# A change to a kernel

A Trainium2 kernel in raw Bass. Each change is traced through the code before it is run; then its result is given, and at the end why.

## The inputs

The reference program's inputs, by name, type and shape:

~~~text
x: float32 [6250, 512]
src: int32 [100000]
dst: int32 [100000]
node_vec1: float32 [6250, 1]
L0_gnn_W1: float32 [512, 8]
L0_gnn_b1: float32 [8]
L0_gnn_gamma: float32 [8]
L0_gnn_beta: float32 [8]
L0_gnn_W2: float32 [8, 512]
L0_gnn_b2: float32 [512]
L0_ffn_w_gate: float32 [1408, 512]
L0_ffn_w_up: float32 [1408, 512]
L0_ffn_w_down: float32 [512, 1408]
L1_gnn_alpha: float32 []
L1_gnn_W: float32 [512, 512]
L1_gnn_b: float32 [512]
L1_ffn_switch_w: float32 [16, 512]
L1_ffn_switch_b: float32 [16]
L1_ffn_expert_w: float32 [16, 512, 512]
L1_ffn_expert_b: float32 [16, 512]
~~~

## The kernel

This version passes the check below. Parts that the changes do not touch are left out, as marked.

~~~python
import concourse.bass as bass
from concourse import mybir
from contextlib import ExitStack
F32 = mybir.dt.float32
F32R = mybir.dt.float32r
BF16 = mybir.dt.bfloat16
F16 = mybir.dt.float16
I32 = mybir.dt.int32
I16 = mybir.dt.int16
U32 = mybir.dt.uint32
ALU = mybir.AluOpType
ACT = mybir.ActivationFunctionType
AX = mybir.AxisListType.X
ds = bass.ds
P = 128
N = 6250
D = 512
DK = D // P
# ... lines 19 to 25 left out
U = 20
# ... lines 27 to 67 left out
NX = 16
# ... lines 69 to 76 left out
class Steps:
    def __init__(self, eng, sem):
        self.eng, self.sem, self.n, self.i, self.per = eng, sem, 0, None, 0
# ... lines 80 to 84 left out
    def step(self, ins):
        ins.then_inc(self.sem, 1)
        if self.i is None:
            self.n += 1
            self.eng.wait_ge(self.sem, self.n)
        else:
            self.k += 1
            self.eng.wait_ge(self.sem, self.i * self.per + (self.start + self.k))
def bc(ap, shape):
    return ap.to_broadcast(list(shape))
def wait_alone(eng, sem, value, fence):
    eng.wait_ge(sem, value)
# ... lines 97 to 116 left out
    both = eng.value_load(ranges[0:1, ds(t, 1)], min_val=UNITS, max_val=(CU + 1) * UNITS + C - 1)
# ... lines 118 to 122 left out
def build_unit(nc, dve, c0, units, units_done, dstT, first, numbers, rel, onehot, msg, rest, mstage, split, related, ready, used, msg_ready):
    with dve.Fori(0, units) as b:
# ... lines 125 to 129 left out
        nc.vector.tensor_copy(hi, msg[:, at, :]).then_inc(split, 1)
        dve.wait_ge(split, n * 3 + 1)
        nc.vector.tensor_tensor(rest[:], msg[:, at, :], hi, ALU.subtract).then_inc(split, 1)
        dve.wait_ge(split, n * 3 + 2)
        nc.vector.tensor_copy(mid, rest[:]).then_inc(split, 1)
        dve.wait_ge(split, n * 3 + 3)
# ... lines 136 to 146 left out
    both = nc.s_assert_within(eng.snap(ahead), UNITS, (CU + 1) * UNITS + C - 1, skip_runtime_bounds_check_because="checked when it was loaded")
# ... lines 148 to 165 left out
def stage_units_beside(nc, act, t, ahead, units_done, room, ranges, msg, mstage, staged, used, msg_ready):
    c0, units = range_loaded(nc, act, ahead)
    act.reg_mov(room, 1)
    with act.Fori(0, units) as b:
# ... lines 170 to 172 left out
        nc.scalar.copy(mstage[:], msg[:, chunk_at(nc, c0, b, 0, U), :]).then_inc(staged, 1)
# ... lines 174 to 202 left out
        last = nc.tensor.matmul(acc[j * HX:(j + 1) * HX, :], zerob[:], identb[:], start=False, stop=True)
    return last
GROUPS = ((0, 1, 2, 3), (4, 5, 6))
# ... lines 206 to 272 left out
class Part:
    def __init__(self, gate=nothing, up=nothing, low=nothing, down=nothing, prepare=nothing, build=nothing, sums=nothing, layer1=nothing,
# ... lines 275 to 278 left out
        self.prepare = prepare
        self.build, self.sums, self.layer1 = build, sums, layer1
        self.stats, self.scale, self.norm, self.turn = stats, scale, norm, turn
# ... lines 282 to 288 stand in the diff
        def pb(ctx, name, shape, dt):
            return ctx.enter_context(nc.psum_tensor(name, shape, dt))
        stage_sems = []
        def sem(name):
            stage_sems.append(nc.alloc_semaphore(name=name))
            return stage_sems[-1]
# ... lines 295 to 311 left out
        ident = sb(whole, "ident", [P, P], F32)
# ... lines 313 to 328 left out
        s = {n: sem("a_" + n) for n in (
            "ext_out const cleared src_in dst_in w1_in stats xn xT_ps xT h_ps h_used "
            "dve lists_f lists_ps lists_used lo_hi ol oh hist_used hist "
            "span var std degs degs_std span_ps spanr row_ps ranges lows highs numbers pool hid1 stored ".split())}
        x_in = [[sem(f"a_x_in{j}_{k}") for k in range(G)] for j in range(2)]
        with ExitStack() as ctx:
# ... lines 335 to 358 left out
            var = sb(ctx, "var", [P, 2, G], F32)
# ... lines 360 to 363 left out
            rs = sb(ctx, "rs", [P, 2, G, 2], F32)
            xT = sb(ctx, "xT", [P, 2, D], F32)
# ... lines 366 to 375 left out
            pT = [pb(ctx, f"pT{i}", [P, D], F32) for i in range(2)]
# ... lines 377 to 384 left out
            def _(sp):
# ... lines 386 to 394 left out
                def load(i, k):
                    if i >= 2:
                        sp.wait_ge(s["xT_ps"], (i - 2) * G + k + 1)
# ... lines 398 to 418 left out
            def _(pool):
# ... lines 420 to 434 left out
                nc.gpsimd.memset(dstT[:, C:DX], FAR).then_inc(s["const"], 1)
# ... lines 436 to 438 left out
            def _(dve):
# ... lines 440 to 445 left out
                def variance(i):
# ... lines 447 to 452 left out
                    dve.sem_inc(s["var"], 1)
                def scales(i):
                    dve.wait_ge(s["std"], i + 1)
# ... lines 456 to 522 left out
                dve.wait_ge(s["const"], 1)
# ... lines 524 to 569 left out
            def _(act):
                def std(i):
                    act.wait_ge(s["var"], i + 1)
                    nc.scalar.activation(rs[:, i % 2, :, 0], var[:, i % 2], ACT.Sqrt).then_inc(s["std"], 1)
                def norm(i, k):
                    act.wait_ge(s["stats"], i + 1)
                    nc.scalar.activation(xt[:, i % 2, k, :], xt[:, i % 2, k, :], ACT.Identity,
                                         bias=rs[:, i % 2, k, 1:2], scale=rs[:, i % 2, k, 0:1]).then_inc(s["xn"], 1)
                std(0)
                for i in range(G):
# ... lines 580 to 582 left out
                    for k in range(G):
                        T = i * G + k
                        act.wait_ge(s["xT_ps"], T + 1)
                        if T >= 2:
                            act.wait_ge(s["h_ps"], T - 1)
                        nc.scalar.copy(xT[:, T % 2, :], pT[T % 2][:]).then_inc(s["xT"], 1)
# ... lines 589 to 595 left out
                    nc.scalar.copy(h1[:, i * G:(i + 1) * G, :].rearrange("p a b -> p (a b)"), hidden_at(i)).then_inc(s["h_used"], 1)
# ... lines 597 to 599 left out
            def _(pe):
                pe.wait_ge(s["const"], 1)
# ... lines 602 to 613 left out
                def spans():
                    pe.wait_ge(s["span"], 1)
                    pe.wait_ge(s["lists_used"], 4)
                    nc.tensor.transpose(pL[0][0:2 * NT, 0:EP], span[:].rearrange("p a b -> p (a b)"),
                                        ident[0:EP, 0:EP]).then_inc(s["span_ps"], 1)
                def span_row():
                    pe.wait_ge(s["spanr"], 1)
                    nc.tensor.transpose(pL[1][0:1, 0:2 * NT], spanr[:], ident[0:2 * NT, 0:2 * NT]).then_inc(s["row_ps"], 1)
                first = {1: lambda: turn_list(2), 2: lambda: turn_list(3), 4: spans, 6: span_row}
                def turn(i, k):
                    T = i * G + k
                    pe.wait_ge(s["xn"], T + 1)
                    if T >= 2:
                        pe.wait_ge(s["xT"], T - 1)
                    for c in range(DK):
                        last = nc.tensor.transpose(pT[T % 2][:, c * P:(c + 1) * P], xt[:, i % 2, k, c * P:(c + 1) * P], ident[:])
                    last.then_inc(s["xT_ps"], 1)
                def layer1(i, k):
# ... lines 632 to 636 left out
                    pe.wait_ge(s["xT"], T + 1)
# ... lines 638 to 662 left out
        onehot = sb(ffn, "onehot", [P, U, P], BF16)
        mstage = sb(ffn, "mstage", [P, U, H3], BF16)
        next_stage()
        s = {n: sem("b_" + n) for n in (
            "numbered lanes ext_in fence small_in wq ps hi lo_done dve msg onehot used agg agg_used var std hid2 stored "
            "tail picked d_wq d_ps d_hi d_lo d_out evens odds blanked besides prod reduced parts far numbers related staged fetched".split())}
        w_in = [sem(f"b_w_in{j}") for j in range(2)]
        wd_in = sem("b_wd_in")
        lo_in = [sem(f"b_lo_in{j}") for j in range(LB)]
        hi_in = [sem(f"b_hi_in{j}") for j in range(LB)]
        landed = [sem(f"b_landed{h}") for h in range(2)]
        with ExitStack() as ctx:
# ... lines 675 to 679 left out
            var = sb(ctx, "bvar", [P, NT], F32)
# ... lines 681 to 712 left out
            pW = pb(ctx, "pW", [P, 2, DK, P], F32)
# ... lines 714 to 726 left out
            def _(sp):
# ... lines 728 to 734 left out
                def wide(q):
# ... lines 736 to 738 left out
                    sp.dma_start(wraw[:, q % 2, :, :].rearrange("p a b -> p (a b)"), w[q // 2 * P:(q // 2 + 1) * P, :]).then_inc(w_in[q % 2], 16)
# ... lines 740 to 1012 left out
            def _(pe):
# ... lines 1014 to 1064 left out
                for t in range(NT):
                    j = t % 2
                    pe.wait_ge(s["agg_used"], t + 1)
                    sum_rows(nc, pe, t, ahead, units_done, ranges, mstages[j], identb, zerob, pW[:, j, 0, 0:H3], pairs[j],
                             s["onehot"], s["staged"], s["used"]).then_inc(s["agg"], 1)
        next_stage()
        s = {n: sem("c_" + n) for n in (
# ... lines 1072 to 1074 left out
        landed = [sem(f"c_landed{h}") for h in range(2)]
        lo_in = [sem(f"c_lo_in{j}") for j in range(LC)]
        hi_in = [sem(f"c_hi_in{j}") for j in range(LC)]
        x_in = [sem(f"c_x_in{k}") for k in range(G)]
        x2_out = [sem(f"c_x2_out{k}") for k in range(G)]
        row_out = [sem(f"c_row_out{j}") for j in range(2)]
        wd_in = [sem(f"c_wd_in{j}") for j in range(2)]
        with ExitStack() as ctx:
# ... lines 1083 to 1087 left out
            xT = [sb(turned, f"xT{g}", [P, 2, DK, len(ks) * P], F32R) for g, ks in enumerate(GROUPS)]
# ... lines 1089 to 1120 left out
            var = part("variance", 2, 4)
            rs = part("scale and bias", 2, 4, 2)
# ... lines 1123 to 1166 left out
            def _(sp):
# ... lines 1168 to 1182 left out
                for j in range(COLS):
                    for m in range(3):
                        at = j * HX + m * H
                        sp.dma_start(w2b[at:at + H, :], W2).then_inc(s["small_in"], 16)
                for m in range(3):
                    sp.dma_start(w2b[H3 + m:H3 + m + 1, :], b2.rearrange("(a n) -> a n", a=1)).then_inc(s["small_in"], 16)
                for g in range(LC, MC):
                    low(g)
                sp.dma_start(nv[:, 0:NT - 1], node_vec[0:full, :].rearrange("(t p) a -> p (t a)", p=P)).then_inc(s["small_in"], 16)
                sp.dma_start(nv[0:LAST, NT - 1:NT], node_vec[full:N, :]).then_inc(s["small_in"], 16)
# ... lines 1193 to 1214 left out
            def _(pe):
# ... lines 1216 to 1236 left out
                pe.wait_ge(s["small_in"], SMALL_IN)
                units_done = tally(pe, "units_done2")
                def sums(i, k, j):
# ... lines 1240 to 1244 left out
                    elif j == 0:
                        wait_alone(pe, s["xT_lo"], T + 1, s["fence_pe"])
                    else:
                        wait_alone(pe, s["aggT"], T, s["fence_pe"])
                    sum_columns(nc, pe, T, units_done, ranges, own_rows[:, j, :], mstage, identb, zerob, sums_at(i, k), pairs,
                                s["onehot"], s["used"]).then_inc(s["agg"], 1)
                def layer1(i, k, j):
# ... lines 1252 to 1258 left out
                    nc.tensor.matmul(layer_at(i, k), aggT[:, j, :], w2b[:], start=True, stop=True).then_inc(s["conv"], 1)
                def turn(i, k, j):
                    T = i * G + k
                    wait_alone(pe, s["xn"], T + 1, s["fence_pe"])
                    if not opens(i, k):
                        wait_alone(pe, s["xT_lo"], T + 1, s["fence_pe"])
# ... lines 1265 to 1267 left out
                    last.then_inc(s["xT_ps"], 1)
# ... lines 1269 to 1278 left out
                def gate(i, g, f):
                    step = steps_before(i, g, f)
                    if f == 0:
                        wait_alone(pe, s["xT_lo"], i * G + (GROUPS[g][-1] + 2), s["fence_pe"])
# ... lines 1283 to 1307 left out
            def _(act):
# ... lines 1309 to 1325 left out
                def sums(i, k, j):
                    T = i * G + k
                    act.wait_ge(s["agg"], T + 1)
                    before_tile(act, "conv", i, k - j, 1)
                    nc.scalar.copy(aggT[:, j, :], sums_at(i, k)).then_inc(s["aggT"], 1)
                def layer1(i, k, j):
                    T = i * G + k
                    act.wait_ge(s["conv"], T + 1)
# ... lines 1334 to 1338 left out
                def scale(i, g):
                    n = len(GROUPS[g])
                    act.wait_ge(s["var"], i * 2 + (g + 1))
                    nc.scalar.activation(rs[:, 0, 0:n, 0], var[:, 0, 0:n], ACT.Sqrt).then_inc(s["std"], 1)
                def norm(i, k, j):
                    T, g = i * G + k, int(k >= 4)
                    act.wait_ge(s["rs"], i * 2 + (g + 1))
                    if j >= 2:
                        act.wait_ge(s["xT_ps"], T - 1)
                    nc.scalar.activation(xn[:, j % 2, :], xr[:, k, :], ACT.Identity, bias=rs[:, 0, j, 1:2],
                                         scale=rs[:, 0, j, 0:1]).then_inc(s["xn"], 1)
                def turn(i, k, j):
                    T, g = i * G + k, int(k >= 4)
                    act.wait_ge(s["xT_ps"], T + 1)
                    nc.scalar.copy(xT[g][:, 0, :, j * P:(j + 1) * P], turn_at(i, k)).then_inc(s["xT_hi"], 1)
# ... lines 1354 to 1358 left out
                def up(i, g, f):
# ... lines 1360 to 1368 left out
                    nc.scalar.copy(hT[:, slot, 0, 0:n], sil[:, 0:n]).then_inc(s["h_hi"], 1)
                def scale_rows(i, g):
                    n = len(GROUPS[g])
                    act.wait_ge(s["var2"], i * 2 + (g + 1))
                    nc.scalar.activation(rs[:, 1, 0:n, 0], var[:, 1, 0:n], ACT.Sqrt).then_inc(s["std2"], 1)
                def rows(i, k, j):
# ... lines 1375 to 1379 left out
                    nc.scalar.activation(xn[:, j % 2, :], xr[:, k, :], ACT.Identity, bias=rs[:, 1, j, 1:2],
                                         scale=rs[:, 1, j, 0:1]).then_inc(s["xn2"], 1)
                    act.wait_ge(s["xn2"], T + 1)
                    nc.scalar.copy(pair[:, k % 2, 0, :], xn[:, j % 2, :]).then_inc(s["row_hi"], 1)
# ... lines 1384 to 1386 left out
            def _(dve):
# ... lines 1388 to 1424 left out
                    build_unit(nc, dve, *at_tile.pop(0), units_done, dstT, first_id[:], numbers, rel, pairs, msg, mrest, mstage, s["split"], s["related"], s["onehot"], s["used"], s["msg"])
                    own.step(nc.vector.tensor_scalar_add(first_id[:], first_id[:], float(P)))
                def layer1(i, k, j):
                    T = i * G + k
                    if isinstance(i, int) and i == 0:
                        dve.wait_ge(s["small_in"], SMALL_IN)
# ... lines 1431 to 1451 left out
                def stats(i, g):
                    dve.wait_ge(s["x1"], i * G + (GROUPS[g][-1] + 1))
                    dve.wait_ge(s["xT_lo"], i * G + (GROUPS[g][0] + 1))
                    stats_of(g, 0, s["var"])
                def scale(i, g):
                    dve.wait_ge(s["std"], i * 2 + (g + 1))
                    scales_of(g, 0, s["rs"])
                def turn(i, k, j):
                    T, g = i * G + k, int(k >= 4)
                    dve.wait_ge(s["xT_hi"], T + 1)
                    nc.vector.tensor_tensor(xT[g][:, 1, :, j * P:(j + 1) * P], turn_at(i, k),
                                            xT[g][:, 0, :, j * P:(j + 1) * P].bitcast(F32), ALU.subtract).then_inc(s["xT_lo"], 1)
# ... lines 1464 to 1490 left out
                def scale_rows(i, g):
# ... lines 1492 to 1494 left out
                    own.step(nc.vector.tensor_copy(rsn[:, :, ds(i * G + GROUPS[g][0], n)], rs[:, 1, 0:n, :].rearrange("p n a -> p a n")))
# ... lines 1496 to 1502 left out
                                      leave=lambda: own.end(G - 2)))
        ffn.close()
        convs.close()
# ... lines 1506 to 1517 stand in the diff
        e_out = [sem(f"e_out{m}") for m in range(ET)]
        route = whole.enter_context(ExitStack())
        index = sb(route, "index", [P, 2, NX * ET], I32)
        with ExitStack() as ctx:
# ... lines 1522 to 1528 left out
            we = sb(ctx, "we", [P, 2, DK, D], F32)
            weT = sb(ctx, "weT", [P, 2, 2, DK, D], F32R)
# ... lines 1531 to 1533 left out
            xe = sb(ctx, "xe", [P, 2, D], F32)
            erT = sb(ctx, "erT", [P, 2, 2, DK, P], F32R)
            ye = sb(ctx, "ye", [P, ET, D], F32)
# ... lines 1537 to 1543 stand in the diff
            third_one = sb(ctx, "third_one", [3, 3], F32)
            blank = sb(ctx, "blank", [P, 1], F32)
            alp = sb(ctx, "alp", [P, 1], F32)
# ... lines 1547 to 1557 stand in the diff
            var = sb(ctx, "dvar", [P, G], F32)
            rs_two = sb(ctx, "drs", [P, 2, 2, G], F32)
            nw = sb(ctx, "dnw", [P, G], F32)
            lg = sb(ctx, "lg", [P, G, NX], F32)
            ex = sb(ctx, "ex", [P, G, NX], F32)
            other = sb(ctx, "other", [P, G, NX], F32)
            top = sb(ctx, "top", [P, G], F32)
            rt = sb(ctx, "rt", [P, G], F32)
            oh16 = sb(ctx, "oh16", [P, G, NX], F32)
            oh16b = sb(ctx, "oh16b", [P, G, NX], BF16)
            base = sb(ctx, "base", [P, G + 1, NX], F32)
            w16 = sb(ctx, "w16", [P, G, NX], F32)
# ... lines 1570 to 1574 left out
            names = sb(ctx, "names", [P, G, 2, NX * ET], BF16)
            table = sb(ctx, "table", [P, 2, NX * ET], F32)
            sums_banks = ExitStack()
            pV = pb(sums_banks, "pV", [P, 2, D], F32)
            pT = pb(sums_banks, "pT3", [P, DK, P], F32)
            pX = pb(sums_banks, "pX3", [P, DK, P], F32)
# ... lines 1581 to 1587 stand in the diff
            ids = pb(ctx, "ids", [P, 512], F32)[:, 0:P]
            pC, pM = pS[:, 0:2 * G * NX], pS[:, 2 * G * NX:2 * G * NX + 2 * NX * ET]
            block = ctx.enter_context(nc.Block())
# ... lines 1591 to 1632 left out
            def plan(**step):
                def table(places):
                    return {place: [(k, step[n]) for n, k in names if n in step] for place, names in places.items()}
                early = table({
# ... lines 1637 to 1640 left out
                    (3, 1): (("logits", 0), ("turn", 1), ("norm", 2)),
# ... lines 1642 to 1665 left out
            def turned_rows(i, k):
                if isinstance(i, int) and i == G - 1 and k % 2 == 1:
                    return pT, aT[:, 1]
                return pX, xfT[:]
            sizes = [min(P, CAP - j * P) for j in range(ET)]
            experts = [(e * ET + m, e, m, sizes[m]) for e in range(NX) for m in range(ET)]
            @block.gpsimd
            def _(pool):
# ... lines 1674 to 1680 left out
                nc.gpsimd.affine_select(out=tri[:, 0, :], in_=tri[:, 0, :], compare_op=ALU.is_ge, fill=0.0,
                                        base=0, pattern=[[1, P]], channel_multiplier=-1).then_inc(s["const"], 1)
# ... lines 1683 to 1710 left out
                for f, e, m, n in experts:
                    pool.wait_ge(es["y"], f + 1)
                    nc.gpsimd.indirect_dma_start(out, bass.IndirectOffsetOnAxis(ap=index[0:n, 1, f:f + 1], axis=0), ye[0:n, m, :], None,
                                                 bounds_check=N - 1, oob_is_err=False).then_inc(e_out[m], 16)
                    if e + 2 < NX:
                        gather(e + 2, m)
                for m in range(ET):
# ... lines 1718 to 1727 stand in the diff
                    wait_alone(sp, s["x3"], T + (FREE - 1), s["fence_sp"])
                    sp.dma_start(res[:, third_of(k), :], x2_rows[ds(T * P, P), :]).then_inc(s["loads"], 16)
                    wait_alone(sp, s["loads"], T * 16 + 16, s["loaded"])
                def keep(i, k):
                    T = i * G + k
                    wait_alone(sp, s["x3"], T + (1 + FREE), s["fence_sp"])
# ... lines 1734 to 1736 left out
                def place(i, _):
                    wait_alone(sp, s["placed"], i + 1, s["fence_sp"])
# ... lines 1739 to 1745 left out
                        wait_alone(sp, o_out[k], i * 16, s["fence_sp"])
                    sp.dma_start(out[ds(T * P, rows_), :], agg[0:rows_, ds(T, 1), :].rearrange("p a b -> p (a b)")).then_inc(o_out[k], 16)
                sp.wait_ge(s["bg3"], 1)
# ... lines 1749 to 1755 stand in the diff
                keep(G - 1, G - 4)
                finish(G - 3, G - 2)
                keep(G - 1, G - 3)
# ... lines 1759 to 1769 left out
                    finish(G - 2, k)
                place(G - 1, None)
                sp.wait_ge(er_in[0][ET - 1], 16)
# ... lines 1773 to 1796 stand in the diff
                    pe.sem_inc(s[n], FREE)
                pe.sem_inc(s["mm_done"], 3)
                nc.tensor.matmul(pV[:, 1, :], ident[:], agg[:, 0, :], start=True, stop=True).then_inc(s["mm_done"], 1)
# ... lines 1800 to 1803 left out
                def loaded(register, top_):
                    return nc.s_assert_within(pe.snap(register), 1, top_, skip_runtime_bounds_check_because="checked when it was loaded")
                load_ahead(ahead_tile, tile_units(pe, 0))
                load_ahead(ahead_unit, unit(pe, 0))
                def sums(i, k):
                    T = i * G + k
                    with pe.Fori(0, loaded(ahead_tile, CN)):
                        u = count(pe, at_unit, CN - 2)
                        pair = loaded(ahead_unit, FIRST * FIRST * RING)
# ... lines 1813 to 1833 left out
                def turn_sums(i, k):
                    T = i * G + k
                    wait_alone(pe, s["scaled"], T + 1, s["fence_pe"])
                    wait_alone(pe, s["aT"], T + FREE, s["fence_pe"])
                    for c in range(DK):
                        last = nc.tensor.transpose(pT[:, c, :], scaled[:, k % 2, c * P:(c + 1) * P], ident[:])
                    last.then_inc(s["aT_ps"], 1)
                def convolve(i, k):
# ... lines 1842 to 1847 stand in the diff
                        nc.tensor.matmul(pW[:], aT[:, k % 2, c, :], wgT[:, c, :], start=(c == 0), stop=False)
                    nc.tensor.matmul(pW[:], tri[0:3, 1, :], bg3[:], start=False, stop=True).then_inc(s["conv"], 1)
                def turn(i, k):
                    T = i * G + k
                    wait_alone(pe, s["xf"], T + 1, s["fence_pe"])
                    two = isinstance(i, int) and i == G - 1 and k > 0
                    wait_alone(pe, s["xT"], T + FREE - int(two), s["fence_pe"])
                    into, _ = turned_rows(i, k)
                    for c in range(DK):
                        last = nc.tensor.transpose(into[:, c, :], xf[:, k % 2, c * P:(c + 1) * P], ident[:])
                    last.then_inc(s["xT_ps"], 1)
                def logits(i, k):
                    T = i * G + k
                    wait_alone(pe, s["xT"], T + (1 + FREE), s["fence_pe"])
                    if k == 0:
                        wait_alone(pe, s["lg"], i + 1, s["fence_pe"])
                    for c in range(DK):
                        last = nc.tensor.matmul(pR[:, k * NX:(k + 1) * NX], turned_rows(i, k)[1][:, c, :], swT[:, c, :],
                                                start=(c == 0), stop=(c == DK - 1))
                    last.then_inc(s["logits"], 1)
                def cumulate(i, _):
                    wait_alone(pe, s["onehot"], i + 1, s["fence_pe"])
                    wait_alone(pe, s["map_free"], i + 1, s["fence_pe"])
                    for m in range(2):
                        last = nc.tensor.matmul(pC[:, m * G * NX:(m + 1) * G * NX], tri[:, m, :],
                                                oh16b[:].rearrange("p a b -> p (a b)"), start=True, stop=True)
                    last.then_inc(s["cum"], 1)
                def fill(i, _):
                    wait_alone(pe, s["mapped"], i + 1, s["fence_pe"])
                    for k in range(G):
                        last = nc.tensor.matmul(pM, slot[:, k, :], names[:, k].rearrange("p a b -> p (a b)"), start=(k == 0), stop=(k == G - 1))
# ... lines 1879 to 1892 stand in the diff
                        pe.wait_ge(es["xT_lo"], f - 1)
                    for c in range(DK):
                        last = nc.tensor.transpose(pXT[f % 2][:, c, 0:n], xe[0:n, f % 2, c * P:(c + 1) * P], ident[0:n, 0:n])
                    last.then_inc(es["xT_ps"], 1)
                def product(f, e, m, n):
                    pe.wait_ge(es["xT_lo"], f + 1)
                    if m == 0:
                        pe.wait_ge(es["wT_lo"], (e + 1) * DK)
                    if f >= 2:
                        pe.wait_ge(es["biased"], f - 1)
                    terms = [(j, k, c) for j, k in ((0, 0), (1, 0), (0, 1)) for c in range(DK)]
                    for j, k, c in terms:
                        last = nc.tensor.matmul(pY[f % 2][0:n, :], erT[:, f % 2, j, c, 0:n], weT[:, e % 2, k, c, :],
                                                start=(j, k, c) == terms[0], stop=(j, k, c) == terms[-1])
                    last.then_inc(es["y_ps"], 1)
# ... lines 1908 to 1913 left out
                logits(G - 2, 3)
                for k in range(4, G):
                    turn(G - 2, k)
                    logits(G - 2, k)
                turn(G - 1, 0)
                for k in range(1, G):
                    turn(G - 1, k)
                    logits(G - 1, k - 1)
                    if k == 1:
                        cumulate(G - 2, None)
# ... lines 1924 to 1940 stand in the diff
                act.wait_ge(s["blank"], 1)
# ... lines 1942 to 1952 stand in the diff
                def scale(i, k):
                    T = i * G + k
                    act.wait_ge(s["whole"], T + 1)
                    act.wait_ge(s["aT_ps"], T + before(k))
                    nc.scalar.activation(scaled[:, k % 2, :], agg_at(T), ACT.Identity, scale=invdeg[:, ds(T, 1)]).then_inc(s["scaled"], 1)
                def sums_out(i, k):
                    T = i * G + k
                    act.wait_ge(s["aT_ps"], T + (1 + FREE))
                    act.wait_ge(s["conv"], T + before(k))
                    nc.scalar.copy(aT[:, k % 2], pT[:]).then_inc(s["aT"], 1)
                def residual(i, k):
                    T = i * G + k
                    act.wait_ge(s["loaded"], T + 1)
                    nc.scalar.activation(res[:, third_of(k), :], res[:, third_of(k), :], ACT.Identity, bias=rsn[:, 1, ds(T, 1)],
                                         scale=rs1[:, ds(T, 1)]).then_inc(s["res"], 1)
                def stats(i, _):
                    act.wait_ge(s["var"], i + 1)
                    nc.scalar.activation(scales_at(i)[:, 0, :], var[:], ACT.Sqrt).then_inc(s["std"], 1)
                def norm(i, k):
                    T = i * G + k
                    act.wait_ge(s["rs"], i + 1)
                    wait_alone(act, s["xT_ps"], T + before(k), s["fence_act"])
                    nc.scalar.activation(xf[:, k % 2, :], agg_at(T), ACT.Identity, bias=scales_at(i)[:, 1, k:k + 1],
                                         scale=scales_at(i)[:, 0, k:k + 1]).then_inc(s["xf"], 1)
                def turn(i, k):
                    T = i * G + k
                    act.wait_ge(s["xT_ps"], T + (1 + FREE))
                    two = isinstance(i, int) and i == G - 1 and k > 0
                    act.wait_ge(s["logits"], T + FREE - int(two))
                    turned, into = turned_rows(i, k)
                    nc.scalar.copy(into, turned[:]).then_inc(s["xT"], 1)
                def routes(i, _):
                    act.wait_ge(s["lg_done"], i + 1)
                    nc.scalar.activation(ex[:].rearrange("p a b -> p (a b)"), lg[:].rearrange("p a b -> p (a b)"),
                                         ACT.Exp).then_inc(s["expd"], 1)
                def finish(i, k):
                    T = i * G + k
                    act.wait_ge(s["placed"], i + 1)
                    wait_alone(act, x3_out[k], (i + 1) * 16, s["fence_act"])
                    nc.scalar.activation(agg_at(T), agg_at(T), ACT.Identity, bias=finish_at(i)[:, 1, k:k + 1],
                                         scale=finish_at(i)[:, 0, k:k + 1]).then_inc(s["z"], 1)
# ... lines 1994 to 2003 stand in the diff
                        act.wait_ge(es["xT_ps"], f - 1)
                    nc.scalar.activation(xe[0:n, f % 2, :], er[0:n, e % 2, m, 0:D], ACT.Identity, bias=er[0:n, e % 2, m, D + 1:D + 2],
                                         scale=er[0:n, e % 2, m, D:D + 1]).then_inc(es["xe"], 1)
                def copy_rows(f, e, m, n):
                    act.wait_ge(es["xT_ps"], f + 1)
                    if f >= 2:
                        act.wait_ge(es["y_ps"], f - 1)
                    nc.scalar.copy(erT[:, f % 2, 0, :, 0:n], pXT[f % 2][:, :, 0:n]).then_inc(es["xT"], 1)
# ... lines 2012 to 2048 left out
                for f, e, m, n in experts:
# ... lines 2050 to 2053 left out
                    if e + 1 < NX:
                        copy_weights(e + 1, m)
            @block.vector
            def _(dve):
                own = Steps(dve, s["dve"])
                dve.sem_inc(s["x3"], FREE)
                dve.sem_inc(s["lg"], 1)
# ... lines 2061 to 2071 left out
                dve.wait_ge(s["const"], 1)
# ... lines 2073 to 2081 left out
                dve.sem_inc(s["bg3"], 1)
                dve.wait_ge(s["small_in"], 48)
# ... lines 2084 to 2116 left out
                def residual(i, k):
                    T = i * G + k
                    wait_alone(dve, s["conv"], T + (1 + FREE), s["fence_dve"])
                    wait_alone(dve, s["res"], T + (1 + FREE), s["fence_dve"])
                    own.step(nc.vector.scalar_tensor_tensor(agg_at(T), pW[:], alp[:], res[:, third_of(k), :], ALU.mult, ALU.add))
                    dve.sem_inc(s["x3"], 1)
                    own.step(nc.vector.bn_stats(st[:, k, :], agg_at(T)))
                def stats(i, _):
# ... lines 2125 to 2129 left out
                    dve.sem_inc(s["var"], 1)
                def scales(i, _):
                    wait_alone(dve, s["std"], i + 1, s["fence_dve"])
                    rs = scales_at(i)
                    newton(nc, own, rs[:, 0, :], var[:], nw[:])
                    own.step(nc.vector.scalar_tensor_tensor(rs[:, 1, :], mv[:, :, 0], -1.0, rs[:, 0, :], ALU.mult, ALU.mult))
                    dve.sem_inc(s["rs"], 1)
                full = (P, G, NX)
                routes_of = bc(iota[:, 0:NX].unsqueeze(1), full)
                def routes(i, _):
                    wait_alone(dve, s["logits"], i * G + (G + FREE), s["fence_dve"])
                    own.step(nc.vector.tensor_tensor(lg[:], pR.rearrange("p (a b) -> p a b", b=NX), bc(swb[:].unsqueeze(1), full), ALU.add))
                    dve.sem_inc(s["lg"], 1)
                    own.step(nc.vector.tensor_reduce(top[:], lg[:], AX, ALU.max))
                    own.step(nc.vector.tensor_tensor(lg[:], lg[:], bc(top[:].unsqueeze(2), full), ALU.subtract))
                    dve.sem_inc(s["lg_done"], 1)
                    own.step(nc.vector.tensor_scalar(other[:], lg[:], 0.0, float(NX), ALU.is_lt, ALU.mult))
# ... lines 2147 to 2150 left out
                    dve.sem_inc(s["onehot"], 1)
                c = [col[:, j, :] for j in range(8)]
                def place(i, _):
                    wait_alone(dve, s["cum"], i + 1, s["fence_dve"])
                    for k in range(G):
                        own.step(nc.vector.tensor_tensor(base[:, k + 1, :], pC[:, (G + k) * NX:(G + k + 1) * NX], base[:, k, :], ALU.add))
                    own.step(nc.vector.tensor_tensor(w16[:], pC[:, 0:G * NX].rearrange("p (a b) -> p a b", b=NX), base[:, 0:G, :], ALU.add))
# ... lines 2158 to 2168 left out
                def place_map(i, _):
                    wide = (P, G, NX * ET)
                    nc.vector.tensor_tensor(slot[:], bc(iota[:].unsqueeze(1), (P, G, P)), bc(c[3].unsqueeze(2), (P, G, P)), ALU.is_equal)
                    own.step(nc.vector.tensor_tensor(names[:, :, 1, :], bc(iota[:, 0:NX * ET].unsqueeze(1), wide), bc(c[2].unsqueeze(2), wide),
# ... lines 2173 to 2176 left out
                def place_token(i, _):
                    rs, fin = scales_at(i), finish_at(i)
                    wait_alone(dve, s["expd"], i + 1, s["fence_dve"])
# ... lines 2180 to 2184 left out
                    nc.vector.tensor_copy(tok[:, :, 0:2], rs[:].rearrange("p a g -> p g a"))
                    nc.vector.tensor_copy(tok[:, :, 2], c[4])
                    own.step(nc.vector.tensor_mul(c[5], c[4], rs[:, 0, :]))
                    nc.vector.tensor_scalar_add(fin[:, 0, :], c[5], 1.0)
                    own.step(nc.vector.tensor_mul(fin[:, 1, :], c[4], rs[:, 1, :]))
                    dve.sem_inc(s["placed"], 1)
# ... lines 2191 to 2193 left out
                    dve.sem_inc(s["map_free"], 1)
                third(dve.Fori, ((1, sums), (0, complete), (0, None), (-2, residual), (0, None)),
                      *plan(stats=stats, scales=scales, routes=routes, place=place, token=place_token, map=place_map, filled=filled),
# ... lines 2197 to 2203 stand in the diff
                    nc.vector.tensor_tensor(erT[:, f % 2, 1, :, 0:n], pXT[f % 2][:, :, 0:n],
                                            erT[:, f % 2, 0, :, 0:n].bitcast(F32), ALU.subtract).then_inc(es["xT_lo"], 1)
                sums(G - 1, G - 1)
# ... lines 2207 to 2236 left out
                for f, e, m, n in experts:
                    if f + 1 < len(experts):
                        rows_rest(*experts[f + 1])
                    if e + 1 < NX:
                        weights_rest(e + 1, m)
                    dve.wait_ge(eb_in[e % 2], (e // 2 + 1) * 16)
                    dve.wait_ge(es["y_ps"], f + 1)
                    if e > 0:
                        dve.wait_ge(e_out[m], e * 16)
                    nc.vector.tensor_tensor(ye[0:n, m, :], pY[f % 2][0:n, :], be[0:n, e % 2, :], ALU.add).then_inc(es["biased"], 1)
                    dve.wait_ge(es["biased"], f + 1)
                    nc.vector.scalar_tensor_tensor(ye[0:n, m, :], ye[0:n, m, :], er[0:n, e % 2, m, D + 2:D + 3], er[0:n, e % 2, m, 0:D],
                                                   ALU.mult, ALU.add).then_inc(es["y"], 1)
# ... lines 2250 to 2264 left out
def split3(nc, own, out3, val, rest):
    parts = [out3[:, 0:NT, j * H:(j + 1) * H] for j in range(3)]
    r = [rest[:, j, :].rearrange("p (t f) -> p t f", f=H) for j in range(2)]
    own.step(nc.vector.tensor_copy(parts[0], val[:]))
    own.step(nc.vector.tensor_tensor(r[0], val[:], parts[0], ALU.subtract))
# ... lines 2270 to 2275 stand in the diff
def kernel(**inputs):
    import numpy as np
    import concourse.bacc as bacc
    from concourse.bass_utils import run_bass_kernel_spmd
# ... lines 2280 to 2286 stand in the diff
        args.append(nc.dram_tensor(f"in_{name}", a.shape, mybir.dt.from_np(a.dtype), kind="ExternalInput").ap())
    args.append(nc.dram_tensor("out_0", (N, D), F32, kind="ExternalOutput").ap())
    program(nc, *args)
    r = run_bass_kernel_spmd(nc, [arrays], core_ids=[0])
    return r.results[0]["out_0"]
~~~

## The check

Each version is built for the chip and then run in the instruction-level simulator with its race detector on. The run must end, and the outputs must be finite and agree with the reference within bounds. A version can fail by a data race, a semaphore race, a deadlock, NaN or inf, wrong values, a read of memory that it has not written, or a refusal by the build. The simulator fills memory that was never written with NaN and refuses most reads of bytes that still belong to an earlier tile. The race detector takes semaphore waits and drains, with what follows from them, as order. Queue order serves between TensorE's matmuls and transposes, except in the row-tile case below; on another engine it does not order a compute instruction's write after an earlier compute instruction's read, whatever the distance. It also counts as data races, when nothing orders them, two engines on one PSUM bank and 32-partition quadrant, reads included; two matmuls from different row tiles of one tiling mode into one bank and quadrant; and two Pool instructions in which different Q7 cores both read or both write the same 16 partitions, the cores being counted from each operand's start partition. A wait on an engine's compute instruction covers its earlier compute instructions. Most reads of SBUF or PSUM bytes last written under another tensor's name are refused, padding included.

## Change 1, to the kernel above

~~~diff
--- before.py
+++ after.py
@@ -282,7 +282,7 @@
         self.residual, self.stats_rows, self.scale_rows, self.rows = residual, stats_rows, scale_rows, rows
         self.enter, self.leave = enter, leave
 def program(nc, x, src, dst, node_vec, W1, b1, gamma, beta, W2, b2, w_gate, w_up, w_down,
-            alpha, Wg, bg, switch_w, switch_b, expert_w, expert_b, out):
+            alpha, WgT, bg, switch_wT, switch_b, expert_wT, expert_b, out):
     with ExitStack() as whole:
         def sb(ctx, name, shape, dt):
             return ctx.enter_context(nc.sbuf_tensor(name, shape, dt))
@@ -1506,12 +1506,12 @@
         next_stage()
         s = {n: sem("d_" + n) for n in (
             "w_in small_in bias_in fence fence_sp fence_pe fence_dve fence_act rows_ready rows_used oh_ready mm_done added whole "
-            "loaded loads const bg3 wT_ps wT scaled aT_ps aT conv res x3 var std rs xf xT_ps xT logits lg_done lg expd onehot cum placed "
+            "loaded loads const bg3 scaled aT_ps aT conv res x3 var std rs xf xT_ps xT logits lg_done lg expd onehot cum placed "
             "mapped map_ps map_free z tok_out tok_free indexed blank cleared dve pool".split())}
         landed = [sem(f"d_landed{h}") for h in range(2)]
         x3_out = [sem(f"d_x3_out{k}") for k in range(G)]
         o_out = [sem(f"d_o_out{k}") for k in range(G)]
-        es = {n: sem("e_" + n) for n in "wT_ps wT wT_lo xe xT_ps xT xT_lo y_ps biased y".split()}
+        es = {n: sem("e_" + n) for n in "wT wT_lo xe xT_ps xT xT_lo y_ps biased y".split()}
         ew_in = [sem(f"e_w_in{j}") for j in range(2)]
         eb_in = [sem(f"e_b_in{j}") for j in range(2)]
         er_in = [[sem(f"e_r_in{j}_{m}") for m in range(ET)] for j in range(2)]
@@ -1537,7 +1537,7 @@
             sb(ctx, "rest_of_rows", [P, RING * Q * D - in_rows], F32)
             oh = sb(ctx, "oh3", [P, 2, Q, P], F16)
             bases = sb(ctx, "bases", [P, NT], F32)
-            wg = sb(ctx, "wg", [P, DK, D], F32)
+            between = sb(ctx, "between", [P, 4, D], F32)
             wgT = sb(ctx, "wgT", [P, DK, D], F32)
             bg3 = sb(ctx, "bg3", [3, D], BF16)
             bgp = sb(ctx, "bgp", [3, 2, D], BF16)
@@ -1547,11 +1547,10 @@
             swT = sb(ctx, "swT", [P, DK, NX], F32)
             swb = sb(ctx, "swb", [P, NX], F32)
             tri = sb(ctx, "tri", [P, 2, P], BF16)
-            scaled, xf = wg[:, 0:2, :], wg[:, 2:4, :]
+            scaled, xf = between[:, 0:2, :], between[:, 2:4, :]
             aT = sb(ctx, "aT", [P, 2, DK, P], F32)
             xfT = sb(ctx, "xfT", [P, DK, P], F32)
             res = sb(ctx, "res", [P, 3, D], F32)
-            sw = aT[0:NX, 0].rearrange("p a b -> p (a b)")
             rs1 = sb(ctx, "rs1", [P, NT], F32)
             st = sb(ctx, "dst", [P, G, 6], F32)
             mv = sb(ctx, "dmv", [P, G, 2], F32)
@@ -1581,7 +1580,6 @@
             pW = pb(sums_banks, "pW3", [P, D], F32)
             pR = pb(sums_banks, "pR", [P, 512], F32)[:, 0:G * NX]
             sums_banks.close()
-            pWT = [pb(ctx, f"pWT{j}", [P, DK, P], F32) for j in range(2)]
             pXT = [pb(ctx, f"pXT{j}", [P, DK, P], F32) for j in range(2)]
             pY = [pb(ctx, f"pY{j}", [P, D], F32) for j in range(2)]
             pS = pb(ctx, "pS", [P, 512], F32)
@@ -1718,10 +1716,10 @@
                     pool.wait_ge(e_out[m], NX * 16)
             @block.sync
             def _(sp):
-                sp.dma_start(wg[:], Wg.rearrange("(m p) d -> p m d", p=P)).then_inc(s["w_in"], 16)
+                sp.dma_start(wgT[:], WgT.rearrange("(c p) d -> p c d", p=P)).then_inc(s["w_in"], 16)
                 sp.dma_start(res[0:3, 0, :], bg.partition_broadcast(3)).then_inc(s["bias_in"], 16)
                 sp.dma_start(alp[:], alpha.partition_broadcast(P)).then_inc(s["small_in"], 16)
-                sp.dma_start(sw, switch_w).then_inc(s["small_in"], 16)
+                sp.dma_start(swT[:], switch_wT.rearrange("(c p) n -> p c n", p=P)).then_inc(s["small_in"], 16)
                 sp.dma_start(swb[:], switch_b.partition_broadcast(P)).then_inc(s["small_in"], 16)
                 def load(i, k):
                     T = i * G + k
@@ -1749,7 +1747,7 @@
                 third(sp.Fori, ((1, load), (0, None), (-2, keep), (0, None)), *plan(token=place, finish=finish),
                       lambda i: None, lambda: None)
                 def load_weights(e):
-                    sp.dma_start(we[:, e % 2, :, :], expert_w[e].rearrange("(m p) d -> p m d", p=P)).then_inc(ew_in[e % 2], 16)
+                    sp.dma_start(we[:, e % 2, :, :], expert_wT[e].rearrange("(c p) d -> p c d", p=P)).then_inc(ew_in[e % 2], 16)
                 def load_bias(e):
                     sp.dma_start(be[:, e % 2, :], expert_b[e].partition_broadcast(P)).then_inc(eb_in[e % 2], 16)
                 load(G - 1, G - 1)
@@ -1773,24 +1771,12 @@
                 for k in range(G):
                     finish(G - 1, k)
                 for e in range(2, NX):
-                    sp.wait_ge(es["wT_ps"], (e - 1) * DK)
+                    sp.wait_ge(es["wT_lo"], (e - 1) * DK)
                     load_weights(e)
                     sp.wait_ge(es["biased"], (e - 1) * ET)
                     load_bias(e)
             @block.tensor
             def _(pe):
-                pe.wait_ge(s["w_in"], 16)
-                for c in range(DK):
-                    if c > 0:
-                        pe.wait_ge(s["wT"], c)
-                    for m in range(DK):
-                        last = nc.tensor.transpose(pW[:, m * P:(m + 1) * P], wg[:, m, c * P:(c + 1) * P], ident[:])
-                    last.then_inc(s["wT_ps"], 1)
-                pe.wait_ge(s["small_in"], 48)
-                for c in range(DK):
-                    last = nc.tensor.transpose(pT[:, 0, c * NX:(c + 1) * NX], sw[:, c * P:(c + 1) * P], ident[0:NX, 0:NX])
-                last.then_inc(s["wT_ps"], 1)
-                pe.wait_ge(s["wT"], DK + 1)
                 pe.wait_ge(s["const"], 1)
                 pe.wait_ge(s["added"], 1)
                 for n in ("aT_ps", "conv", "xT_ps", "logits"):
@@ -1842,6 +1828,8 @@
                     T = i * G + k
                     if isinstance(i, int) and T == 0:
                         pe.wait_ge(s["bg3"], 1)
+                        pe.wait_ge(s["w_in"], 16)
+                        pe.wait_ge(s["small_in"], 48)
                     wait_alone(pe, s["aT"], T + (1 + FREE), s["fence_pe"])
                     wait_alone(pe, s["x3"], T + FREE, s["fence_pe"])
                     for c in range(DK):
@@ -1879,14 +1867,6 @@
                     last.then_inc(s["map_ps"], 1)
                 third(pe.Fori, ((1, sums), (0, turn_sums), (0, None), (-1, convolve), (0, None)),
                       *plan(turn=turn, logits=logits, cumulate=cumulate, fill=fill), lambda i: None, lambda: None)
-                def turn_weights(e, c):
-                    if c == 0:
-                        pe.wait_ge(ew_in[e % 2], (e // 2 + 1) * 16)
-                    if e * DK + c >= 2:
-                        pe.wait_ge(es["wT_lo"], e * DK + c - 1)
-                    for m in range(DK):
-                        last = nc.tensor.transpose(pWT[c % 2][:, m, :], we[:, e % 2, m, c * P:(c + 1) * P], ident[:])
-                    last.then_inc(es["wT_ps"], 1)
                 def turn_rows(f, e, m, n):
                     pe.wait_ge(es["xe"], f + 1)
                     if f >= 2:
@@ -1924,17 +1904,11 @@
                 fill(G - 2, None)
                 logits(G - 1, G - 1)
                 cumulate(G - 1, None)
-                turn_weights(0, 0)
-                turn_weights(0, 1)
                 fill(G - 1, None)
-                turn_weights(0, 2)
-                turn_weights(0, 3)
                 turn_rows(*experts[0])
                 for f, e, m, n in experts:
                     if f + 1 < len(experts):
                         turn_rows(*experts[f + 1])
-                    if e + 1 < NX:
-                        turn_weights(e + 1, m)
                     product(f, e, m, n)
             @block.scalar
             def _(act):
@@ -1942,11 +1916,6 @@
                 for t in range(CLEARED, NT):
                     nc.scalar.copy(agg[:, t, :], bc(blank[:], (P, D))).then_inc(s["cleared"], 1)
                 act.sem_inc(s["cleared"], 1)
-                for c in range(DK):
-                    act.wait_ge(s["wT_ps"], c + 1)
-                    nc.scalar.copy(wgT[:, c, :], pW[:]).then_inc(s["wT"], 1)
-                act.wait_ge(s["wT_ps"], DK + 1)
-                nc.scalar.copy(swT[:].rearrange("p a b -> p (a b)"), pT[:, 0, 0:DK * NX]).then_inc(s["wT"], 1)
                 for n in ("aT", "xT", "res"):
                     act.sem_inc(s[n], FREE)
                 act.sem_inc(s["z"], 1)
@@ -1994,10 +1963,11 @@
                 third(act.Fori, ((0, scale), (0, sums_out), (0, residual), (0, None), (0, None)),
                       *plan(stats=stats, norm=norm, turn=turn, routes=routes, finish=finish), lambda i: None, lambda: None)
                 def copy_weights(e, c):
-                    act.wait_ge(es["wT_ps"], e * DK + c + 1)
+                    if c == 0:
+                        act.wait_ge(ew_in[e % 2], (e // 2 + 1) * 16)
                     if e >= 2:
                         act.wait_ge(es["y_ps"], (e - 1) * ET)
-                    nc.scalar.copy(weT[:, e % 2, 0, c, :], pWT[c % 2][:].rearrange("p a b -> p (a b)")).then_inc(es["wT"], 1)
+                    nc.scalar.copy(weT[:, e % 2, 0, c, :], we[:, e % 2, c, :]).then_inc(es["wT"], 1)
                 def norm_rows(f, e, m, n):
                     act.wait_ge(er_in[e % 2][m], (e // 2 + 1) * 16)
                     if f >= 2:
@@ -2197,7 +2167,7 @@
                       lambda i: own.body(i, G * 2 + 2 + 6 + 8 + (G + 14 + ET) + 1, 2), lambda: own.end(G - 3))
                 def weights_rest(e, c):
                     dve.wait_ge(es["wT"], e * DK + c + 1)
-                    nc.vector.tensor_tensor(weT[:, e % 2, 1, c, :], pWT[c % 2][:].rearrange("p a b -> p (a b)"),
+                    nc.vector.tensor_tensor(weT[:, e % 2, 1, c, :], we[:, e % 2, c, :],
                                             weT[:, e % 2, 0, c, :].bitcast(F32), ALU.subtract).then_inc(es["wT_lo"], 1)
                 def rows_rest(f, e, m, n):
                     dve.wait_ge(es["xT"], f + 1)
@@ -2270,6 +2240,7 @@
     own.step(nc.vector.tensor_copy(parts[1], r[0]))
     own.step(nc.vector.tensor_tensor(r[1], r[0], parts[1], ALU.subtract))
     own.step(nc.vector.tensor_copy(parts[2], r[1]))
+TURNED = {'L1_gnn_W': (1, 0), 'L1_ffn_switch_w': (1, 0), 'L1_ffn_expert_w': (0, 2, 1)}
 _INS = ['x', 'src', 'dst', 'node_vec1', 'L0_gnn_W1', 'L0_gnn_b1', 'L0_gnn_gamma', 'L0_gnn_beta', 'L0_gnn_W2',
         'L0_gnn_b2', 'L0_ffn_w_gate', 'L0_ffn_w_up', 'L0_ffn_w_down', 'L1_gnn_alpha', 'L1_gnn_W', 'L1_gnn_b',
         'L1_ffn_switch_w', 'L1_ffn_switch_b', 'L1_ffn_expert_w', 'L1_ffn_expert_b']
@@ -2280,7 +2251,8 @@
     nc = bacc.Bacc("TRN2", target_bir_lowering=False, num_devices=1)
     arrays, args = {}, []
     for name in _INS:
-        a = np.ascontiguousarray(inputs[name])
+        a = np.asarray(inputs[name])
+        a = np.ascontiguousarray(np.transpose(a, TURNED[name]) if name in TURNED else a)
         if a.ndim == 0:
             a = a.reshape(1)
         arrays[f"in_{name}"] = a
~~~

### Trace

1. Hunks in order.
- `program` arguments: `Wg`, `switch_w` and `expert_w` become turned versions.
- Semaphores: d-stage `wT_ps` and `wT` go, and e-stage `wT_ps` goes.
- SBUF: `wg` becomes `between`, of the same size; `scaled` and `xf` view it; the `sw` alias on `aT` goes.
- PSUM: the two `pWT` tensors go.
- SP: loads `wgT`, `swT` and `we` directly; `load_weights` is now gated on `wT_lo`.
- PE: the opening transposes go; `convolve` at T = 0 gains waits on `w_in` and `small_in`; `turn_weights` goes.
- ACT: the opening copies go; `copy_weights` reads `we` and waits on `ew_in`.
- DVE: `weights_rest` reads `we`.
- Host: `TURNED` transposes three inputs.

2. Host layout. Formerly `transpose(pW[:, m*P:(m+1)*P], wg[:, m, c*P:(c+1)*P], ident[:])` gave wgT[q, c, d] = Wg[d, c*128+q]. Now `"(c p) d -> p c d"` on the (1, 0) transpose gives WgT[c*128+q, d], the same value. For `swT`, (512, 16) becomes [128, 4, 16], matching the tile. The experts use (0, 2, 1), so we[q, c, d] = W[d, c*128+q], which is what pWT held. `_INS` order matches the parameters. Values agree.

3. Are `wgT` and `swT` read before they land? The readers are `convolve` and `logits`. `convolve` at T = 0 waits `w_in` 16 and `small_in` 48, and three DMAs (`alp`, `swT`, `swb`) still make 48. The first `logits` needs `xT`, hence `xf`, `rs`, `var` and a residual that waits on `conv`; it comes after that convolve. The guard fires only for an integer i. The bg3 wait beside it sits under the same guard. The initial `x3` credit comes before the bg3 work, so the `x3` wait would not order bg3. The new waits share that guard.

4. `between`: `scale` writes `scaled[:, k % 2, :]` and increments `scaled`; `turn_sums` waits `scaled` T+1 before reading. `xf` has the same shape of handshake. `aT` is first written by `sums_out`, whose increment `convolve` awaits. No unwritten read here.

5. Expert weights. For e = 0, ACT waits `ew_in[0]` 16 at c = 0 and copies four chunks in queue; DVE waits `wT` 1..4, so its read of `we` follows the load through ACT. For e = 2, SP waits `wT_lo` 4: all four DVE reads of expert 0, each behind its ACT copy, are done before the slot is overwritten. For e = 15, SP waits 56 = 14*4, covering expert 13 in the same slot. `weT` reuse waits `y_ps` (e-1)*ET. Is there a cycle? In expert e's loop ACT wants expert e+1's load, which needs `wT_lo` = e*4, finished during expert e-2's loop, and `biased` up to expert e-2. Those lie earlier, so no cycle. ACT copying F32 SBUF into F32R, and DVE subtracting two SBUF inputs that both start at partition 0, are legal operands.

6. Removed waits. PE no longer waits `wT` DK+1, which had also put PE behind ACT's `agg` clears. PE still waits `const` and `added` before `agg[:, 0, :]`. Who raises `added` is left out. ACT's printed clears touch only t >= CLEARED, and the value of CLEARED is left out.

7. PSUM layout. A bank holds 512 fp32 per partition. Under `sums_banks`: `pV` [P, 2, 512] takes two banks, `pT` one, `pX` one, `pW` one, `pR` one: six in all, banks 0-5 counted in allocation order. Then `sums_banks.close()` releases them.
Before: `pWT` 2, `pXT` 2, `pY` 2 refill exactly six, then `pS` and `ids` take banks 6 and 7. Without reuse the sum would be 14 banks against 8, so reuse after the close is what the passing code depends on.
After: `pXT` takes 0-1, `pY` takes 2-3, `pS` takes 4 and `ids` takes 5. Bank 4 is `pW`; bank 5 is `pR`. Banks 6 and 7 stay empty.

8. Are `pS` and `pW` live together? `pC` and `pM` are views of `pS`. `cumulate` and `fill` are passed to the same `third(pe.Fori, ...)` as `convolve`, so they run interleaved with convolves of later tiles. With G = 7 (GROUPS lists 0 to 6) and NX = 16, `cumulate` writes columns 0-223 with `start=True`, onto columns that a convolve fills across 0-511.

9. Does a wait nevertheless order them? `cumulate(0)` waits `onehot` 1 and `map_free` 1 only. Neither says that DVE's `residual` has finished reading `pW` for a tile whose convolve PE has already issued. `residual` waits `conv` and `res`, not the cumulate. In the other direction, after `cum` DVE's `place` reads `pC` over G+1 steps, while PE's next `convolve` waits only `aT` T+1+FREE and `x3` T+FREE. `x3` is raised by `residual`, not by `place`, so a convolve may overwrite `pC` as `place` reads it. The placements inside `plan` are partly left out, but routes for group i depend on that group's residuals, so its cumulate comes after them.
The Trainium skill's PSUM page states that two engines on one bank and quadrant at once collide, even at disjoint columns. PE write against DVE read in bank 4 is such a pair.

10. `ids` on `pR`: `logits` writes `pR` columns 0-111 and DVE `routes` reads them. The uses of `ids` are left out, so this stays a second overlap without a traced partner. In the tail, `pXT` on `pV` and `pY` on `pT`/`pX` are used only after the `xe` and `er_in` chain, and they change nothing in the finding.

11. Competing symptoms. A residual reading columns just overwritten by `cumulate` would also be a read under another tensor's name, and any value reaching the output would be wrong. The missing order between PE's write and DVE's read is the root and holds whichever access comes first in time, so an unordered PSUM access is the likeliest first report; the foreign-name read is next. The layout and weight handshakes hold. Forecast: removing `pWT` slides `pS` and `ids` onto the live banks `pW` and `pR`, and the run fails with a data race in PSUM.

Verdict before the run: it fails with a data race (chance of passing: 5 in 100).

### Result

The version failed with a data race.

~~~text
PsumBankConflict: PSUM bank conflict (core 0): PE WRITE(pR) and the earlier DVE READ(ids) both use PSUM bank 5, partitions 0-31, and nothing orders them: the earlier instruction is DVE instruction #2872 and engine PE is only synchronized with DVE instructions through #2870.
Prior Instruction I-45586 : DVE TensorScalarPtr out=[dt.float16@oh3_set:R[DVE_tmp_45584][[1792, 128], [1, 896]]] in=[dt.float32@ids_set:[[512, 128], [0, 7], [1, 128]], dt.float32@bases_set:R[DVE_tmp_45595][[49, 128], [1, 1]], dt.int16@dstT_set:R[DVE_tmp_45601][[1134, 128], [1, 7], [0, 128]]] op0=AluOpType.add reverse0=False op1=AluOpType.is_equal reverse1=False apply_transpose=False is_tensor_scalar_addr=False is_scalar_tensor_tensor=True is_tensor_tensor_scan=False negate_second_output=False  update:S[d_oh_ready]++1
Current Instruction I-37326 :  PE Matmult out=[dt.float32@pR_set:[[512, 128], [1, 16]]] in=[dt.float32@swT_set:[[64, 128], [1, 16]], dt.float32@xfT_set:[[512, 128], [1, 128]]] start_tensor_calc=True stop_tensor_calc=False tile_size=(128, 128) tile_position=(0, 0) 
~~~

## Trying a fix

Steps 7 and 10 found it: with `pWT` gone, `ids` falls to bank 5 beside `pR`. DVE instruction #2872 reads `ids`; PE, synchronized only through #2870, writes `pR`. Holding `pWT`'s two banks also cures the same slip of `pS` on `pW`.

~~~diff
--- before.py
+++ after.py
@@ -1581,4 +1581,5 @@
             pR = pb(sums_banks, "pR", [P, 512], F32)[:, 0:G * NX]
             sums_banks.close()
+            pb(ctx, "banks_apart", [P, 2, D], F32)
             pXT = [pb(ctx, f"pXT{j}", [P, DK, P], F32) for j in range(2)]
             pY = [pb(ctx, f"pY{j}", [P, D], F32) for j in range(2)]
~~~

The unused tensor fills banks 0 and 1, so `pXT` takes 2-3, `pY` 4-5, `pS` 6 and `ids` 7, exactly as in the passing kernel: eight banks in all. The expert weights still skip PSUM. The remaining risk is a later fault in the tail, where the first `copy_weights` no longer waits for PE and may overwrite `agg` tiles. The load it awaits, whose place is left out, likely comes after their last use. Chance of passing: 85 in 100.

The patched version passed the check.

The pass confirms the spacer, though it was not run on a chip. The patch cures the fault: `pS` leaves `pW`'s bank and `ids` leaves `pR`'s, with no wait added. It gives up the two PSUM banks that the change freed; the turned inputs and removed transposes stay. No run tested `pS` on `pW` alone. The try's remaining risk rests on left-out lines, both for the place of the first expert load and for the `agg` tiles that its copy may overwrite; the pass names no line.

## Why change 1 failed

The deciding rule is that no two engines may use one PSUM bank and quadrant unless something orders them; the check states it, and the Trainium skill's PSUM page gives the reason. Before the change `pWT`, though meant for the expert weights, also served as a spacer that kept `pS` and `ids` off the released banks.

A chip could meet this fault too (not run): the page reports a collision error with wrong reads when accesses coincide, and the matmul's columns 0-15 lie within the 0-127 that DVE reads, so `ids` data could also be overwritten.

The trace in hindsight. The forecast was right. Step 7 decided it: its bank count puts `ids` in bank 5, which the message confirms. The first conflict reported was the pair that step 10 left as "a second overlap without a traced partner", because the reads of `ids` are left out; steps 9 and 11 bet on `pS`/`pW`, which no message tests. Step 9 leaned on the partly unprinted `plan`, and step 6 on the unseen `added` and `CLEARED`. The patched version's pass also agrees with steps 2 to 5 on layouts and weight handshakes.

To carry over. When a change removes or resizes a PSUM tensor allocated after an early release of banks, recount every later bank: the tensor may have been the spacer that kept live tensors off the released banks still in use.
